# A change to a kernel

A Trainium2 kernel in raw Bass. Each change is traced through the code before it is run; then its result is given, and at the end why.

## The inputs

The reference program's inputs, by name, type and shape:

~~~text
x: float32 [4096, 128]
adj: float32 [4096, 4096]
L0_gnn_W_proj: float32 [128, 128]
L0_gnn_b_proj: float32 [128]
L0_gnn_W_gcn: float32 [128, 128]
L0_gnn_b_gcn: float32 [128]
L0_ffn_Wg: float32 [8, 128]
L0_ffn_bg: float32 [8]
L0_ffn_W1: float32 [8, 512, 128]
L0_ffn_b1: float32 [8, 512]
L0_ffn_W2: float32 [8, 128, 512]
L0_ffn_b2: float32 [8, 128]
~~~

## The kernel

This version passes the check below. Parts that the changes do not touch are left out, as marked.

~~~python
import numpy as np
import concourse.bass as bass
from concourse import mybir
from contextlib import ExitStack
P = 128
# ... lines 6 to 12 stand in the diff
    fp32, bf16, fp16, i32 = mybir.dt.float32, mybir.dt.bfloat16, mybir.dt.float16, mybir.dt.int32
    ALU, ACT, AX = mybir.AluOpType, mybir.ActivationFunctionType, mybir.AxisListType
    N, D = x.shape
    C = N // P
    TOPK = 350
    EPS = 1e-5
    E, H = b2.shape[0], w1.shape[2]
    HB = H // P
    NB = N // IW
    NK = C // CK
    NBUF = 4
    R = 4
    SEG = P // R
    STEPS = 15
    SUB = IW // P
    Q = 2 * SUB
    RS = N + TS
    NT = 2 * N // TS + E
# ... lines 31 to 38 stand in the diff
    FIX = NK + OUT + 1
    STEP0 = FIX + 7
    TIE = STEP0 + STEPS
    END = START[-1] + 14
    NOWHERE = 1 << 20
    xs = nc.dram_tensor("routed_rows", (E * RS + TS, ROW), fp32).ap()
    ys = nc.dram_tensor("expert_rows", (2 * N, D), fp32).ap()
    ctx = ExitStack()
    with ctx:
        ctx.enter_context(nc.allow_low_precision(reason="counts of at most 128 are exact"))
        def sb(name, shape, dt=fp32):
            return ctx.enter_context(nc.sbuf_tensor(name, shape, dt))
        def sem(name):
            return ctx.enter_context(nc.semaphore(name))
        xres = sb("xres", [P, C, D])
        g_sb = sb("g_sb", [P, C, D])
        feat_t = sb("feat_t", [P, N])
        w1h, w1l = sb("w1h", [P, E, H], fp16), sb("w1l", [P, E, H], fp16)
        w2h, w2l = sb("w2h", [P, E, HB, D], fp16), sb("w2l", [P, E, HB, D], fp16)
        wstage = sb("wstage", [P, E * H // 2])
        abuf = sb("abuf", [P, NBUF, CK, IW])
        tbuf = sb("tbuf", [P, NBUF, CK, IW])
        ind = sb("ind", [P, NBUF, CK, IW], bf16)
# ... lines 62 to 71 stand in the diff
        yin = a_flat[:, 5120:5120 + 4 * IW].rearrange("p (q k c d) -> p q k c d", q=2, k=2, d=D)
        relu = t_flat[:, 0:2 * HB * TS].rearrange("p (q h s) -> p q h s", q=2, h=HB)
        t_half = t_flat[:, 2 * HB * TS:].bitcast(fp16)
# ... lines 75 to 78 left out
        ident = sb("ident", [P, P])
        ones_f = sb("ones_f", [P, P])
        ones_bf = sb("ones_bf", [P, P], bf16)
        before = sb("before", [P, P], bf16)
# ... lines 83 to 85 left out
        wp_sb = sb("wp_sb", [P, D])
        wg_sb = sb("wg_sb", [P, D])
        bp_sb = sb("bp_sb", [P, 1])
        bg_sb = sb("bg_sb", [P, 1])
# ... lines 90 to 92 left out
        b2_f = sb("b2_f", [2, E, D])
        b2_h = sb("b2_h", [2, E, D], fp16)
        b2_hl = sb("b2_hl", [2, E, D], fp16)
# ... lines 96 to 98 left out
        stats = sb("stats", [P, C, 6])
        mean = sb("mean", [P, C])
        var = sb("var", [P, C])
        rstd = sb("rstd", [P, C])
        tmp = sb("tmp", [P, C])
        rowid = sb("rowid", [P, C], i32)
# ... lines 105 to 112 stand in the diff
        flagged = sb("flagged", [P, 2], bf16)
        nflags = sb("nflags", [1, 2])
        redo_i = sb("redo_i", [1, 1], i32)
# ... lines 116 to 124 left out
        row_t = sb("row_t", [P, P])
        bits = sb("bits", [P, STEPS, 4], i32)
        thr = sb("thr", [P, 1])
        cand = sb("cand", [P, 4], i32)
        ncand = sb("ncand", [P, 4], bf16)
# ... lines 130 to 135 stand in the diff
        hit = sb("hit", [P, SUB, E])
        oh = sb("oh", [P, Q, E], bf16)
        eidx = sb("eidx", [P, SUB, E])
# ... lines 139 to 144 left out
        dest = sb("dest", [P, 2, C], i32)
        place = sb("place", [P, Q, E])
        slots = sb("slots", [P, 2, Q], i32)
        base = sb("base", [P, E])
        base_i = sb("base_i", [P, E], i32)
        pad = sb("pad", [P, 2, ROW])
# ... lines 151 to 164 left out
        bank = [ctx.enter_context(nc.psum_tensor(f"bank{i}", [P, 512], fp32)) for i in range(8)]
        ps_feat, ps_cnt = bank[0:2], bank[2:4]
        ps_x2, ps_xn = bank[4], bank[5]
        ps_gate = bank[6][:, 0:SUB * E]
        ps_place = bank[6][:, 64:64 + Q * E].rearrange("p (q e) -> p q e", e=E)
        ps_total = bank[6][:, 64 + Q * E:64 + Q * E + E]
        ps_ncand = bank[7][:, 0:4]
# ... lines 172 to 178 stand in the diff
        s_wst = sem("s_wst")
        s_split = sem("s_split")
        s_const = sem("s_const")
        s_ident = sem("s_ident")
        s_pool = sem("s_pool")
        s_dve = sem("s_dve")
        s_xn1 = sem("s_xn1")
        s_tr = sem("s_tr")
        s_trc = sem("s_trc")
        s_proj = sem("s_proj")
        s_h2 = sem("s_h2")
        s_gp = sem("s_gp")
        s_g = sem("s_g")
# ... lines 192 to 212 left out
        class RoundSems:
            def __init__(self, v):
# ... lines 215 to 219 left out
                self.part = sem("s_part" + v)
                self.tot = sem("s_tot" + v)
                self.keep = sem("s_keep" + v)
# ... lines 223 to 228 stand in the diff
                self.r1 = sem("s_r1" + v)
                self.x2 = sem("s_x2" + v)
                self.st = sem("s_st" + v)
# ... lines 232 to 245 left out
        early, general = RoundSems("_early"), RoundSems("_general")
# ... lines 247 to 266 left out
        def fetch_rows(eng, f, r):
            eng.wait_ge(f.ids, r + 1)
            eng.sem_inc(s_spare, 1)
            for q in range(R):
                row = eng.value_load(ids[0:1, q:q + 1], min_val=0, max_val=N - 1)
                eng.dma_start(rowval[q * SEG:(q + 1) * SEG, :], adj_rows[bass.ds(row, 1), :]
                              .rearrange("o (s f) -> s (o f)", s=SEG)).then_inc(f.rows, 16)
# ... lines 274 to 281 left out
        def read_redo(eng):
            eng.wait_ge(s_redo, 1)
            eng.sem_inc(s_spare, 1)
            return eng.value_load(redo_i[0:1, 0:1], min_val=0, max_val=N)
        def read_rounds(eng):
            eng.wait_ge(s_nr, 1)
            eng.sem_inc(s_spare, 1)
            return eng.value_load(nrounds[0:1, 0:1], min_val=1, max_val=N // R)
        def norm_scale(eng, link, c0, n):
            st, mn, vr, rs, tp = (a[:, c0:c0 + n] for a in (stats, mean, var, rstd, tmp))
            eng.tensor_tensor(mn, st[:, :, 1], st[:, :, 4], ALU.add)
            eng.tensor_tensor(vr, st[:, :, 2], st[:, :, 5], ALU.add)
            link(eng.tensor_tensor(tp, st[:, :, 1], st[:, :, 4], ALU.subtract))
            eng.tensor_scalar(mn, mn, 0.5, None, ALU.mult)
            eng.tensor_scalar(vr, vr, 1.0 / D, EPS, ALU.mult, ALU.add)
            link(eng.tensor_tensor(tp, tp, tp, ALU.mult))
            link(eng.tensor_scalar(tp, tp, 0.25, None, ALU.mult))
            link(eng.tensor_tensor(vr, vr, tp, ALU.add))
            link(eng.tensor_scalar(rs.bitcast(i32), vr.bitcast(i32), -0.5, float(0x5F3759DF), ALU.mult, ALU.add))
            link(eng.tensor_scalar(vr, vr, -0.5, None, ALU.mult))
            for step in range(3):
                link(eng.tensor_tensor(tp, rs, rs, ALU.mult))
                link(eng.tensor_tensor(tp, tp, vr, ALU.mult))
                link(eng.tensor_scalar(tp, tp, 1.5, None, ALU.add))
                last = eng.tensor_tensor(rs, rs, tp, ALU.mult)
                if step < 2:
                    link(last)
            return last
# ... lines 310 to 316 stand in the diff
                sp.dma_start(abuf[:, n % NBUF, :, :], adj_tiles[n // NK, n % NK, :, :, :]).then_inc(s_a[n % NBUF], 16)
            sp.wait_ge(s_padb, 1)
            sp.dma_start(xs[E * RS:E * RS + TS, :].rearrange("(s p) w -> p s w", p=P), pad[:, :, :]
                         ).then_inc(s_padd, 16)
            redo = read_redo(sp)
            with sp.If(redo > 0):
                sp.wait_ge(routed.xn, NB)
                sp.dma_start(xres[:, :, :], x.rearrange("(c p) d -> p c d", p=P)).then_inc(s_xre, 16)
                sp.wait_ge(s_key, 1)
                sp.dma_start(keyrow.rearrange("o (p t) -> o p t", p=P),
                             key[:, :].rearrange("p (o t) -> p o t", o=1)).then_inc(s_keyrow, 16)
                rounds = read_rounds(sp)
                with sp.Fori(0, rounds) as r:
                    fetch_rows(sp, general, r)
                for i in range(2):
                    sp.wait_ge(rerouted.scat[i], NB // 2 * Q * 16)
            sp.wait_ge(s_padr, 1)
            for e in range(E):
                row = sp.value_load(pad_i[0:1, e:e + 1], min_val=0, max_val=E * RS - TS)
                sp.dma_start(xs[bass.ds(row, TS), :].rearrange("(s p) w -> p s w", p=P), pad[:, :, :]
                             ).then_inc(s_pads, 16)
            sp.wait_ge(s_pads, 16 * E)
            sp.wait_ge(s_padd, 16)
            for i in range(2):
                sp.wait_ge(routed.scat[i], NB // 2 * Q * 16)
            sp.wait_ge(s_tab, 1)
            def load_tile(t, u, first=False):
                if not first:
                    sp.wait_ge(s_sc[u], (t - u) // NX * 32)
                    sp.sem_inc(s_spare, 1)
                row = sp.value_load(tile_ri[0:1, bass.ds(t, 1)], min_val=0, max_val=E * RS)
                sp.dma_start(xld[:, u, :, :], xs[bass.ds(row, TS), :].rearrange("(s p) w -> p s w", p=P)
# ... lines 349 to 351 left out
            with sp.Fori(1, NT // NX) as g:
                for u in range(NX):
                    sp.wait_ge(s_sc[u], g * 32)
                    sp.sem_inc(s_spare, 1)
                    row = sp.value_load(tile_ri[0:1, bass.ds(g * NX + u, 1)], min_val=0, max_val=E * RS)
                    sp.dma_start(xld[:, u, :, :], xs[bass.ds(row, TS), :].rearrange("(s p) w -> p s w", p=P)
                                 ).then_inc(s_xl[u], 16)
            for u in range(AHEAD):
                sp.wait_ge(s_sc[u], NT // NX * 32)
                row = sp.value_load(tile_ri[0:1, NT + u:NT + u + 1], min_val=0, max_val=E * RS)
                sp.dma_start(xld[:, u, :, :], xs[bass.ds(row, TS), :].rearrange("(s p) w -> p s w", p=P)
                             ).then_inc(s_xl[u], 16)
            for u in range(NX):
                sp.wait_ge(s_sc[u], NT // NX * 32)
            for g in range(NK):
                if g >= 2:
                    sp.wait_ge(s_sum, g - 1)
                for k in range(2):
                    sp.dma_start(yin[:, g % 2, k, :, :],
                                 ys[k * N + g * IW:k * N + (g + 1) * IW, :].rearrange("(c p) d -> p c d", p=P)
                                 ).then_inc(s_yl[g % 2], 16)
            sp.wait_ge(s_out, NK * 16)
        @block.gpsimd
        def _(pool):
            chain = [s_pool, 0]
            def link(ins):
# ... lines 378 to 395 stand in the diff
            link(pool.affine_select(out=before[:, :], in_=ones_bf[:, :], compare_op=ALU.is_ge, fill=0.0, base=-1,
                                    pattern=[[1, P]], channel_multiplier=-1))
            grid = [[-SEG, R], [0, SEG]]
            link(pool.affine_select(out=same_row[:, :].rearrange("p (r s) -> p r s", r=R),
                                    in_=ones_bf[:, :].rearrange("p (r s) -> p r s", r=R),
                                    compare_op=ALU.is_ge, fill=0.0, base=0, pattern=grid, channel_multiplier=1))
            link(pool.affine_select(out=same_row[:, :].rearrange("p (r s) -> p r s", r=R),
                                    in_=same_row[:, :].rearrange("p (r s) -> p r s", r=R),
                                    compare_op=ALU.is_ge, fill=0.0, base=SEG - 1, pattern=[[SEG, R], [0, SEG]],
                                    channel_multiplier=-1))
            link(pool.tensor_tensor(before_row[:, :], before[:, :], same_row[:, :], ALU.mult))
            pool.iota(rowid[:, :], [[P, C]], base=1, channel_multiplier=1)
            pool.iota(dest[:, :, :], [[N, 2], [P, C]], base=0, channel_multiplier=1)
            pool.iota(eidx_i[:, :, :], [[0, SUB], [-1, E]], base=E, channel_multiplier=0)
            pool.iota(base_i[:, :], [[RS, E]], base=0, channel_multiplier=0)
            pool.iota(tnum_i[:, :, :], [[1, NT + AHEAD], [0, E]], base=0, channel_multiplier=0)
            link(pool.iota(pidx[:, :], [[0, 1]], base=0, channel_multiplier=1))
# ... lines 413 to 419 stand in the diff
            pool.wait_ge(s_padb, 1)
            pool.tensor_copy(eidx[:, :, :], eidx_i[:, :, :])
            pool.tensor_copy(rowidf[:, :], rowid[:, :])
            pool.tensor_copy(base[:, :], base_i[:, :])
            pool.tensor_copy(tnum[:, :, :], tnum_i[:, :, :])
            link(pool.tensor_copy(is_p1[:, :], pidx[0:2, :]))
            link(pool.tensor_scalar(is_p0[:, :], is_p1[:, :], -1.0, 1.0, ALU.mult, ALU.add))
            pool.wait_ge(s_small, 80)
            link(pool.tensor_scalar(b2_f[:, :, :], b2_f[:, :, :], WS, 0.0, ALU.mult, ALU.add))
            link(pool.tensor_copy(b2_h[:, :, :], b2_f[:, :, :]))
            link(pool.tensor_tensor(b2_f[:, :, :], b2_f[:, :, :], b2_h[:, :, :], ALU.subtract))
            link(pool.tensor_scalar(b2_f[:, :, :], b2_f[:, :, :], is_p1[:, 0:1], 0.0, ALU.mult, ALU.add))
            link(pool.tensor_scalar(b2_hl[:, :, :], b2_h[:, :, :], is_p0[:, 0:1], 0.0, ALU.mult, ALU.add))
            pool.tensor_tensor(b2_hl[:, :, :], b2_hl[:, :, :], b2_f[:, :, :], ALU.add).then_inc(s_const, 1)
            def split_weights():
                halves = 0
                for src, hi, lo in ((w1.rearrange("p e h -> p (e h)"), w1h[:, :, :].rearrange("p e h -> p (e h)"),
                                     w1l[:, :, :].rearrange("p e h -> p (e h)")),
                                    (w2.rearrange("p e b d -> p (e b d)"),
                                     w2h[:, :, :, :].rearrange("p e b d -> p (e b d)"),
                                     w2l[:, :, :, :].rearrange("p e b d -> p (e b d)"))):
                    for half in range(2):
                        cols = slice(half * E * H // 2, (half + 1) * E * H // 2)
                        if halves:
# ... lines 444 to 449 stand in the diff
                        pool.tensor_tensor(lo[:, cols], wstage[:, :], hi[:, cols], ALU.subtract).then_inc(s_split, 1)
            def scatter(i, rs):
                pool.wait_ge(rs.sl, i + 1)
                pool.wait_ge(rs.meta, i + 1)
                pool.wait_ge(rs.ax, i + 1)
                for k in range(2):
                    for cc in range(SUB):
                        pool.indirect_dma_start(
                            xs, bass.IndirectOffsetOnAxis(ap=slots[:, i % 2, k * SUB + cc:k * SUB + cc + 1], axis=0),
                            aug[:, i % 2, k, cc, :], None).then_inc(rs.scat[i % 2], 16)
            def scale(i, b, rs):
                pool.wait_ge(rs.st, i + 1)
                norm_scale(pool, link, b * SUB, SUB).then_inc(rs.ns, 1)
            split_weights()
            for i, b in enumerate(ORDER):
# ... lines 465 to 467 left out
            scatter(NB - 1, routed)
            redo = read_redo(pool)
            with pool.If(redo > 0):
                chain[:], before_if = [s_pool2, 0], chain[:]
                for b in range(NB):
# ... lines 473 to 475 left out
            def store_tile(t, u, loop=True):
# ... lines 477 to 479 left out
                for s in range(2):
                    pool.indirect_dma_start(
                        ys, bass.IndirectOffsetOnAxis(ap=xld[:, u, s, D:D + 1].bitcast(i32), axis=0),
                        ysb[:, u, s, :], None, bounds_check=2 * N - 1, oob_is_err=False).then_inc(s_sc[u], 16)
# ... lines 484 to 487 left out
        def _(dve):
            chain = [s_dve, 0]
            def link(ins):
# ... lines 491 to 516 stand in the diff
            def rlink(f, r, ins):
                links[0] += 1
                ins.then_inc(f.chain, 1)
                dve.wait_ge(f.chain, r * CHAIN + links[0])
            def pick_rows(f, r, row):
# ... lines 522 to 524 left out
                dve.scalar_tensor_tensor(row, row, top[:, R - 1:R], row, ALU.is_lt, ALU.mult)
                rlink(f, r, dve.memset(thr[:, :], 0.0))
            def square_rows(f, r):
                dve.wait_ge(f.rows, (r + 1) * 16 * R)
                dve.scalar_tensor_tensor(rowval[:, :], rowval[:, :], 0.0, rowval[:, :], ALU.max, ALU.mult
                                         ).then_inc(f.rsq, 1)
            def count_candidates(f, r, b):
# ... lines 532 to 535 left out
                for k in range(1, 4):
                    last = dve.tensor_scalar(rowbf[:, k, :], rowval[:, :], cand[:, k:k + 1].bitcast(fp32), None,
                                             ALU.is_ge, ALU.add, accum_out=ncand[:, k:k + 1])
                last.then_inc(f.part, 1)
            def raise_threshold(f, r, b):
                dve.wait_ge(f.tot, r * TOTS + b + 1)
                rlink(f, r, dve.scalar_tensor_tensor(okc[:, :], ps_ncand, float(TOPK), cand[:, :].bitcast(fp32),
                                                     ALU.is_ge, ALU.mult))
                rlink(f, r, dve.tensor_reduce(thr[:, :], okc[:, :], AX.X, ALU.max))
            def count_ties(f, r):
# ... lines 546 to 550 left out
                rlink(f, r, dve.tensor_tensor_scan(rowsc[:, :], ones_f[:, :], roweq[:, :], 0.0, ALU.mult, ALU.add))
            def mask_rows(f, r):
                dve.wait_ge(f.tot, (r + 1) * TOTS)
                rlink(f, r, dve.tensor_scalar(need[:, :], ps_tie[:, 0:1], -1.0, float(TOPK), ALU.mult, ALU.add))
                rlink(f, r, dve.tensor_tensor(need[:, :], need[:, :], ps_tie[:, 1:2], ALU.subtract))
                rlink(f, r, dve.scalar_tensor_tensor(roweq[:, :], rowsc[:, :], need[:, 0:1], roweq[:, :],
                                                     ALU.is_le, ALU.mult))
                rlink(f, r, dve.tensor_tensor(rowgt[:, :], rowgt[:, :], roweq[:, :], ALU.add))
                dve.tensor_tensor(rowgt[:, :], rowgt[:, :], rowval[:, :], ALU.mult).then_inc(f.keep, 1)
            def rows_turned(f, r):
                dve.wait_ge(f.rt, r + 1)
                dve.tensor_copy(row_t[:, :], ps_rowt).then_inc(f.rtc, 1)
# ... lines 563 to 577 left out
            def add_features(i, b, rs):
# ... lines 579 to 583 left out
                for cc in range(SUB):
                    last = dve.bn_stats(stats[:, b * SUB + cc, :], xres[:, b * SUB + cc, :])
                last.then_inc(rs.st, 1)
            def normalise(i, b, rs):
# ... lines 588 to 591 left out
                for cc in range(SUB):
                    c = b * SUB + cc
                    last = dve.tensor_scalar(aug[:, q, 0, cc, 0:D], xres[:, c, :], mean[:, c:c + 1],
                                             rstd[:, c:c + 1], ALU.subtract, ALU.mult)
                last.then_inc(rs.xn, 1)
# ... lines 597 to 605 left out
            def choose_second(i, b, rs):
                first_of_max(masked[:, :, :], m2, oh[:, SUB:Q, :]).then_inc(rs.oh, 1)
                dve.tensor_tensor(ex[:, :], m2[:, :], m1[:, :], ALU.subtract).then_inc(rs.df, 1)
            def probabilities(i, b, rs):
# ... lines 610 to 617 left out
                dve.tensor_tensor(aug[:, q, 1, :, D + 1], ex[:, :], p1[:, :], ALU.mult).then_inc(rs.meta, 1)
            def assign(i, rs):
                q = i % 2
                dve.wait_ge(rs.r4, i + 1)
                link(dve.tensor_tensor(place[:, :, :], ps_place,
                                       base[:, :].rearrange("p (o e) -> p o e", o=1).to_broadcast([P, Q, E]), ALU.add))
                link(dve.tensor_tensor(place[:, :, :], place[:, :, :], oh[:, :, :], ALU.mult))
# ... lines 625 to 627 left out
                dve.tensor_tensor(base[:, :], base[:, :], ps_total, ALU.add).then_inc(rs.sl, 1)
                dve.wait_ge(rs.sl, i + 1)
            def indicate(n):
# ... lines 631 to 633 left out
                dve.tensor_scalar(ind[:, n % NBUF, :, :], tbuf[:, n % NBUF, :, :], 0.0, None, ALU.is_gt
                                  ).then_inc(s_ind_d, 1)
            def counts_out(ib):
                dve.wait_ge(s_pe, (ib + 1) * NK)
                dve.tensor_copy(count[:, ib * SUB:(ib + 1) * SUB], ps_cnt[ib % 2][:, 0:SUB]).then_inc(s_cnt, 1)
            for n in range(END):
                if n < NCH:
                    dve.wait_ge(s_a[n % NBUF], (n // NBUF + 1) * 16)
                    buf = abuf[:, n % NBUF, :, :]
                    dve.scalar_tensor_tensor(buf, buf, 0.0, buf, ALU.max, ALU.mult).then_inc(s_sq, 1)
                if 0 < n <= NCH and not ind_on_act(n - 1):
                    indicate(n - 1)
                if n >= NK and n % NK == OUT:
                    if n // NK <= NB:
                        counts_out(n // NK - 1)
                if n == FIX:
# ... lines 650 to 652 left out
                    dve.tensor_tensor(key0[:, :], key0[:, :], rowidf[:, 0:SUB], ALU.mult).then_inc(s_key0, 1)
                if n == FIX + 2:
                    dve.wait_ge(s_keyrow0, 16)
                    pick_rows(early, 0, keyrow0[:, :])
                if n == FIX + 5:
                    square_rows(early, 0)
                if STEP0 < n <= TIE:
                    raise_threshold(early, 0, n - STEP0 - 1)
                if STEP0 <= n < TIE:
                    count_candidates(early, 0, n - STEP0)
                if n == TIE:
                    count_ties(early, 0)
                if n == TIE + 1:
# ... lines 666 to 672 stand in the diff
                    if n == START[i] + AT_ADD:
                        add_features(i, b, routed)
                    if n == START[i] + AT_NORM:
                        normalise(i, b, routed)
                    if n == START[i] + AT_CHOOSE:
                        choose(i, b, routed)
                    if n == START[i] + AT_SECOND:
                        choose_second(i, b, routed)
                    if n == START[i] + AT_PROB:
                        probabilities(i, b, routed)
                    if n == START[i] + AT_ASSIGN:
                        assign(i, routed)
            dve.wait_ge(s_cnt, NB)
# ... lines 686 to 690 left out
            link(dve.tensor_scalar(nflags[:, 1:2], nflags[:, 1:2], float(R), None, ALU.min))
            dve.tensor_tensor(redo_i[:, :], nflags[:, 0:1], nflags[:, 1:2], ALU.subtract).then_inc(s_redo, 1)
            redo = read_redo(dve)
            with dve.If(redo > 0):
                chain[:], before_if = [s_dve2, 0], chain[:]
                for i in range(2):
                    dve.wait_ge(routed.scat[i], NB // 2 * Q * 16)
                link(dve.tensor_copy(base[:, :], base_i[:, :]))
                dve.tensor_tensor(key[:, :], flags[:, :], rowidf[:, :], ALU.mult).then_inc(s_key, 1)
                dve.wait_ge(s_keyrow, 16)
                link(dve.tensor_scalar(keyflag, keyrow, 0.0, None, ALU.is_gt))
                link(dve.tensor_reduce(nflag[:, :], keyflag, AX.X, ALU.add))
                link(dve.tensor_scalar(nflag[:, :], nflag[:, :], 1.0 / R, 0.5 - 0.5 / R, ALU.mult, ALU.add))
                dve.tensor_scalar(nrounds[:, :], nflag[:, :], 1.0, None, ALU.max).then_inc(s_nr, 1)
                rounds = read_rounds(dve)
                with dve.Fori(0, rounds) as r:
                    pick_rows(general, r, keyrow)
                    square_rows(general, r)
                    for b in range(STEPS):
                        count_candidates(general, r, b)
                        raise_threshold(general, r, b)
                    count_ties(general, r)
                    mask_rows(general, r)
                    rows_turned(general, r)
# ... lines 715 to 726 left out
            dve.tensor_copy(pad_i[:, :], base[0:1, :]).then_inc(s_padr, 1)
            first = dve.tensor_tensor(tiles[:, :], base[0:1, :], base_i[0:1, :], ALU.subtract)
            link(first)
            link(dve.tensor_scalar(tiles_i[:, :], tiles[:, :], 1.0 / TS, 0.5 - 0.5 / TS, ALU.mult, ALU.add))
            link(dve.tensor_copy(tiles[:, :], tiles_i[:, :]))
            link(dve.tensor_tensor_scan(ends[:, :], ones_f[0:1, 0:E], tiles[:, :], 0.0, ALU.mult, ALU.add))
            dve.wait_ge(s_split, 4)
            link(dve.tensor_scalar(skip[:, :], tiles[:, :], -float(TS), float(RS), ALU.mult, ALU.add))
# ... lines 735 to 738 left out
            link(dve.tensor_tensor(jump, past,
                                   skip[:, :].rearrange("p (o e) -> p o e", o=1).to_broadcast(TT), ALU.mult))
            link(dve.tensor_reduce(tile_r[:, :], jump, AX.X, ALU.add))
            link(dve.scalar_tensor_tensor(tile_r[:, :], tnum[:, :, 0], float(TS), tile_r[:, :], ALU.mult, ALU.add))
            dve.tensor_scalar(tile_ei[:, :], tile_e[:, :], float(E - 1), None, ALU.min)
            dve.tensor_scalar(tile_ri[:, :], tile_r[:, :], float(E * RS), None, ALU.min).then_inc(s_tab, 1)
            def cut_x(t, q, fresh=False):
                dve.wait_ge(s_xh, t + 1)
                dve.tensor_tensor(xl[:, q, :], bank[4 + q][:, 0:TS], xh[:, q, :], ALU.subtract).then_inc(s_xlo, 1)
            def cut_h(t, q, fresh=False):
                if not fresh:
                    dve.wait_ge(s_y, t - 1)
                for half in range(2):
                    hb = slice(half * HB // 2, (half + 1) * HB // 2)
                    dve.wait_ge(s_relu, t * HB + (half + 1) * HB // 2)
                    dve.tensor_copy(hh[:, q, hb, :], relu[:, q, hb, :]).then_inc(s_hs, 1)
                    dve.wait_ge(s_hs, t * 4 + half * 2 + 1)
                    dve.tensor_tensor(hl[:, q, hb, :], relu[:, q, hb, :], hh[:, q, hb, :], ALU.subtract
# ... lines 757 to 766 left out
            for g in range(NK):
                xb = xres[:, g * CK:(g + 1) * CK, :]
                dve.wait_ge(s_yl[g % 2], (g // 2 + 1) * 32)
                link(dve.tensor_tensor(xb, xb, yin[:, g % 2, 0, :, :], ALU.add))
# ... lines 771 to 787 stand in the diff
                act.wait_ge(rs.r2, i + 1)
                if i:
                    act.wait_ge(rs.r3, i)
                act.activation(xnt[:, :], ps_xn[:, :], ACT.Copy).then_inc(rs.xt, 1)
                if i >= 2:
                    act.wait_ge(rs.scat[q], i // 2 * Q * 16)
                act.activation(aug[:, q, 1, :, 0:D], aug[:, q, 0, :, 0:D], ACT.Copy).then_inc(rs.ax, 1)
            def exp_diff(i, rs):
                act.wait_ge(rs.df, i + 1)
                act.activation(ex[:, :], ex[:, :], ACT.Exp).then_inc(rs.ex, 1)
            def feat_out(ib):
# ... lines 799 to 805 stand in the diff
                    if n >= NBUF:
                        act.wait_ge(s_pe, n - NBUF + 1)
                    act.activation(tbuf[:, n % NBUF, :, :], abuf[:, n % NBUF, :, :], ACT.Tanh).then_inc(s_t, 1)
                if 0 < n <= NCH and ind_on_act(n - 1):
                    act.wait_ge(s_t, n)
                    act.activation(ind[:, (n - 1) % NBUF, :, :], tbuf[:, (n - 1) % NBUF, :, :], ACT.Sign
                                   ).then_inc(s_ind_a, 1)
                if n >= NK and n % NK == OUT:
                    if n // NK <= NB:
                        feat_out(n // NK - 1)
# ... lines 816 to 818 left out
                                  key0[:, :].rearrange("p (o t) -> p o t", o=1)).then_inc(s_keyrow0, 16)
                if n == FIX + 3:
                    fetch_rows(act, early, 0)
# ... lines 822 to 827 stand in the diff
                        copy_norm(i, routed)
                    if n == START[i] + AT_EXP:
                        exp_diff(i, routed)
            redo = read_redo(act)
            with act.If(redo > 0):
# ... lines 833 to 838 stand in the diff
                    exp_diff(b, rerouted)
            def upper_x(t, q, fresh=False):
                act.wait_ge(s_xp, t + 1)
                if not fresh:
                    act.wait_ge(s_h, (t - 1) * HB)
                act.activation(xh[:, q, :], bank[4 + q][:, 0:TS], ACT.Copy).then_inc(s_xh, 1)
            def relu_h(t, q, e, fresh=False):
                if not fresh:
                    act.wait_ge(s_hs, (t - 1) * 4)
                for hb in range(HB):
                    if hb % 2 == 0:
                        act.wait_ge(s_h, t * HB + hb + 2)
                    act.activation(relu[:, q, hb, :], bank[2 * q + hb // 2][:, hb % 2 * TS:(hb % 2 + 1) * TS],
                                   ACT.Relu, bias=b1_sb[:, bass.ds(e * HB + hb, 1)], scale=1.0 / WS
                                   ).then_inc(s_relu, 1)
            def y_out(t, u, q):
                act.wait_ge(s_y, t + 1)
                for s in range(2):
                    last = act.activation(ysb[:, u, s, :], bank[6 + q][:, s * D:(s + 1) * D], ACT.Copy,
                                          scale=xld[:, u, s, D + 1:D + 2])
                last.then_inc(s_yo, 1)
# ... lines 860 to 874 left out
            for g in range(NK):
                act.wait_ge(s_sum, g + 1)
                act.dma_start(out[g * IW:(g + 1) * IW, :].rearrange("(c p) d -> p c d", p=P),
                              xres[:, g * CK:(g + 1) * CK, :]).then_inc(s_out, 16)
        @block.tensor
        def _(pe):
            def transposes(src, dst, done):
                for cc in range(CK):
                    last = pe.transpose(dst[:, cc * P:(cc + 1) * P], src(cc), ident[:, :])
# ... lines 884 to 912 stand in the diff
            def total_candidates(f, r, b):
                pe.wait_ge(f.part, r * TOTS + b + 1)
                pe.matmul(ps_ncand, same_row[:, :], ncand[:, :], start=True, stop=True).then_inc(f.tot, 1)
            def total_ties(f, r):
                pe.wait_ge(f.part, (r + 1) * TOTS)
                pe.matmul(ps_tie[:, 0:1], same_row[:, :], pair[:, 0:1], start=True, stop=True)
                pe.matmul(ps_tie[:, 1:2], before_row[:, :], pair[:, 1:2], start=True, stop=True
                          ).then_inc(f.tot, 1)
# ... lines 921 to 931 stand in the diff
                transposes(lambda cc: feat_t[:, (b * SUB + cc) * P:(b * SUB + cc + 1) * P], ps_x2, rs.r1)
            def normal_transpose(i, rs):
                pe.wait_ge(rs.xn, i + 1)
                if i:
                    pe.wait_ge(rs.xt, i)
                transposes(lambda cc: aug[:, i % 2, 0, cc, 0:D], ps_xn, rs.r2)
            def gate(i, rs):
# ... lines 939 to 941 left out
                for cc in range(SUB):
                    dst = ps_gate[:, cc * E:(cc + 1) * E]
                    pe.matmul(dst, xnt[:, cc * P:(cc + 1) * P], gate_w[:, :], start=True, stop=False)
                    last = pe.matmul(dst, ones_f[0:1, :], gate_b[0:1, :], start=False, stop=True)
                last.then_inc(rs.r3, 1)
            def places(i, rs):
# ... lines 948 to 954 left out
                for j in range(Q):
                    last = pe.matmul(ps_total, ones_bf[:, :], oh[:, j, :], start=(j == 0), stop=(j == Q - 1))
                last.then_inc(rs.r4, 1)
            for n in range(END):
                if n < NCH:
                    ib, k, buf = n // NK, n % NK, n % NBUF
# ... lines 961 to 964 left out
                    for cc in range(CK):
                        c = k * CK + cc
                        pe.matmul(ps_feat[ib % 2][:, :], g_sb[:, c, :], tbuf[:, buf, cc, :],
                                  start=(c == 0), stop=(c == C - 1))
# ... lines 969 to 972 left out
                    for cc in range(CK):
                        c = k * CK + cc
                        for s in range(SUB):
                            last = pe.matmul(ps_cnt[ib % 2][:, s:s + 1], ind[:, buf, cc, s * P:(s + 1) * P],
                                             ones_bf[:, 0:1], start=(c == 0 and s == 0), stop=(c == C - 1),
                                             skip_group_check=True)
                    last.then_inc(s_pe, 1)
                if STEP0 <= n + 1 < TIE:
                    total_candidates(early, 0, n + 1 - STEP0)
                if n + 1 == TIE:
                    total_ties(early, 0)
# ... lines 984 to 990 stand in the diff
                        if i == 0:
                            pe.wait_ge(s_small, 80)
                        if b == 0:
                            pe.wait_ge(fixed_early, 1)
                        features_back(i, b, routed)
                    if n == START[i] + AT_TURN:
                        normal_transpose(i, routed)
                    if n == START[i] + AT_GATE:
                        gate(i, routed)
                    if n == START[i] + AT_PLACE:
# ... lines 1001 to 1004 left out
            with pe.If(redo > 0):
                rounds = read_rounds(pe)
                with pe.Fori(0, rounds) as r:
                    for b in range(STEPS):
                        total_candidates(general, r, b)
# ... lines 1010 to 1015 stand in the diff
                    normal_transpose(b, rerouted)
                    gate(b, rerouted)
                    places(b, rerouted)
            pe.wait_ge(s_split, 4)
            pe.wait_ge(s_tab, 1)
            def turn_x(t, u, fresh=False, round_=0):
# ... lines 1022 to 1024 left out
                for s in range(2):
                    last = pe.transpose(bank[4 + u % 2][:, s * P:(s + 1) * P], xld[:, u, s, 0:D], ident[:, :])
                last.then_inc(s_xp, 1)
            def layer1(t, q, e, fresh=False):
                pe.wait_ge(s_xlo, t + 1)
                for hb in range(HB):
                    if not fresh and hb % 2 == 0:
                        pe.wait_ge(s_relu, (t - 2) * HB + hb + 2)
                    dst = bank[2 * q + hb // 2][:, hb % 2 * TS:(hb % 2 + 1) * TS]
# ... lines 1034 to 1038 left out
            def layer2(t, q, e, fresh=False):
                if not fresh:
                    pe.wait_ge(s_yo, t - 1)
                for hb in range(HB):
                    if hb % 2 == 0:
                        pe.wait_ge(s_hs, t * 4 + hb + 2)
                    hi = w2h[:, bass.ds(e, 1), hb, :].rearrange("p o d -> p (o d)")
                    lo = w2l[:, bass.ds(e, 1), hb, :].rearrange("p o d -> p (o d)")
                    for s in range(2):
                        dst = bank[6 + q][:, s * D:(s + 1) * D]
# ... lines 1049 to 1052 left out
                for s in range(2):
                    last = pe.matmul(bank[6 + q][:, s * D:(s + 1) * D], ones_h[:, :],
                                     b2_hl[:, bass.ds(e, 1), :].rearrange("p o d -> p (o d)"),
                                     start=False, stop=True, skip_group_check=True)
                last.then_inc(s_y, 1)
# ... lines 1058 to 1070 left out
def kernel(**inputs):
# ... lines 1072 to 1075 left out
    N = adj.shape[0]
    C = N // P
    w1, w2, b1 = a["L0_ffn_W1"], a["L0_ffn_W2"], a["L0_ffn_b1"]
    E, H, D = w1.shape
# ... lines 1080 to 1101 left out
~~~

## The check

Each version is built for the chip and then run in the instruction-level simulator with its race detector on. The run must end, and the outputs must be finite and agree with the reference within bounds. A version can fail by a data race, a semaphore race, a deadlock, NaN or inf, wrong values, a read of memory that it has not written, or a refusal by the build. The simulator fills memory that was never written with NaN and refuses most reads of bytes that still belong to an earlier tile.

## Change 1, to the kernel above

~~~diff
--- before.py
+++ after.py
@@ -6,7 +6,7 @@
 IW = 512
 CK = 4
 WS = 128.0
-ROW = 132
+ROW = 130
 TS = 256
 def gnn_moe_layer(nc, x, adj_tiles, adj_rows, w_proj, b_proj, w_gcn, b_gcn,
                   w_gate, b_gate, w1, b1, w2, b2, out):
@@ -31,8 +31,8 @@
     NX = 8
     AHEAD = 2
     NCH = NB * NK
-    ORDER = [b for b in range(1, NB // 2)] + [0] + list(range(NB // 2, NB))
-    START = [19, 27, 35, 42, 48, 54, 60, 67]
+    ORDER = list(range(1, NB // 2 + 1)) + [0] + list(range(NB // 2 + 1, NB))
+    START = [19, 27, 35, 43, 49, 55, 61, 67]
     AT_ADD, AT_NORM, AT_TURN, AT_COPY, AT_GATE = 2, 4, 4, 6, 6
     AT_CHOOSE, AT_SECOND, AT_EXP, AT_PLACE, AT_PROB, AT_ASSIGN = 8, 9, 9, 9, 11, 11
     OUT = 3
@@ -62,10 +62,12 @@
         aug = sb("aug", [P, 2, 2, SUB, ROW])
         xnt = sb("xnt", [P, IW])
         t_flat = tbuf[:, :, :, :].rearrange("p a b c -> p (a b c)")
-        xnorm = t_flat[:, 0:N].rearrange("p (c d) -> p c d", d=D)
-        xnorm_t = t_flat[:, N:2 * N]
-        h2t = ind[:, :, :, :].rearrange("p a b c -> p (a b c)").bitcast(fp32)[:, 0:2 * IW].rearrange(
-            "p (a i) -> p a i", a=2)
+        HC = C // 2
+        xnorm = [w.bitcast(fp32).rearrange("p (c d) -> p c d", d=D)
+                 for w in (w2h[:, :, :, :].rearrange("p e b d -> p (e b d)"),
+                           w2l[:, :, :, :].rearrange("p e b d -> p (e b d)"))]
+        xnorm_t = feat_t
+        h2t = aug[:, :, :, :, :].rearrange("p a b c d -> p (a b c d)")[:, 0:2 * IW].rearrange("p (a i) -> p a i", a=2)
         a_flat = abuf[:, :, :, :].rearrange("p a b c -> p (a b c)")
         xld = a_flat[:, 0:NX * 2 * ROW].rearrange("p (n s w) -> p n s w", n=NX, s=2)
         ysb = a_flat[:, 2560:2560 + NX * TS].rearrange("p (n s d) -> p n s d", n=NX, s=2)
@@ -105,8 +107,8 @@
         rowidf = sb("rowidf", [P, C])
         count = sb("count", [P, C])
         key = sb("key", [P, C])
-        keyrow = xnorm[0:1, :, :].rearrange("o c d -> o (c d)")
-        keyflag = xnorm_t[0:1, :]
+        keyrow = t_flat[0:1, 0:N]
+        keyflag = t_flat[0:1, N:2 * N]
         key0 = sb("key0", [P, SUB])
         keyrow0 = sb("keyrow0", [1, IW])
         flags = sb("flags", [P, C])
@@ -130,6 +132,7 @@
         okc = sb("okc", [P, 4])
         pair = sb("pair", [P, 2], bf16)
         need = sb("need", [P, 1])
+        fixrow = sb("fixrow", [R, D])
         fixed = sb("fixed", [P, R])
         scores = sb("scores", [P, SUB, E])
         masked = sb("masked", [P, SUB, E])
@@ -172,7 +175,8 @@
         ps_tie = bank[7][:, 8:10]
         ps_flag = bank[7][:, 16:18]
         ps_rowt = bank[7][:, 128:256]
-        ps_fix = bank[7][:, 256:256 + R]
+        ps_fixrow = bank[7][0:R, 256:256 + D]
+        ps_fix = bank[7][:, 384:384 + R]
         s_x = sem("s_x")
         s_w = sem("s_w")
         s_small = sem("s_small")
@@ -223,6 +227,8 @@
                 self.rt = sem("s_rt" + v)
                 self.rtc = sem("s_rtc" + v)
                 self.fmm = sem("s_fmm" + v)
+                self.frow = sem("s_frow" + v)
+                self.ft = sem("s_ft" + v)
                 self.fix = sem("s_fix" + v)
         class RouteSems:
             def __init__(self, v):
@@ -310,7 +316,9 @@
         block = ctx.enter_context(nc.Block())
         @block.sync
         def _(sp):
-            sp.dma_start(xres[:, :, :], x.rearrange("(c p) d -> p c d", p=P)).then_inc(s_x, 16)
+            for half in range(2):
+                sp.dma_start(xres[:, half * HC:(half + 1) * HC, :], x[half * N // 2:(half + 1) * N // 2, :]
+                             .rearrange("(c p) d -> p c d", p=P)).then_inc(s_x, 16)
             for n in range(NCH):
                 if n >= NBUF:
                     sp.wait_ge(s_t, n - NBUF + 1)
@@ -378,18 +386,14 @@
                 chain[1] += 1
                 ins.then_inc(chain[0], 1)
                 pool.wait_ge(chain[0], chain[1])
-            pool.dma_start(wp_sb[:, :], w_proj).then_inc(s_w, 16)
-            pool.dma_start(wg_sb[:, :], w_gcn).then_inc(s_w, 16)
-            pool.dma_start(bp_sb[:, :], b_proj.rearrange("(p o) -> p o", o=1)).then_inc(s_w, 16)
-            pool.dma_start(bg_sb[:, :], b_gcn.rearrange("(p o) -> p o", o=1)).then_inc(s_w, 16)
+            link(pool.memset(ident[:, :], 0.0))
+            pool.affine_select(out=ident[:, :], in_=ident[:, :], compare_op=ALU.not_equal, fill=1.0, base=0,
+                               pattern=[[-1, P]], channel_multiplier=1).then_inc(s_ident, 1)
             pool.dma_start(b1_sb[:, :], b1).then_inc(s_small, 16)
             pool.dma_start(gate_w[:, :], w_gate).then_inc(s_small, 16)
             pool.dma_start(gate_b[:, :], b_gate.rearrange("(o e) -> o e", o=1)).then_inc(s_small, 16)
             for i in range(2):
                 pool.dma_start(b2_f[i:i + 1, :, :], b2.rearrange("(o e) d -> o e d", o=1)).then_inc(s_small, 16)
-            link(pool.memset(ident[:, :], 0.0))
-            pool.affine_select(out=ident[:, :], in_=ident[:, :], compare_op=ALU.not_equal, fill=1.0, base=0,
-                               pattern=[[-1, P]], channel_multiplier=1).then_inc(s_ident, 1)
             pool.memset(ones_bf[:, :], 1.0)
             pool.memset(ones_f[:, :], 1.0)
             link(pool.memset(ones_h[:, :], 1.0))
@@ -413,7 +417,6 @@
             for b in range(STEPS):
                 for k in range(4):
                     pool.memset(bits[:, b, k:k + 1], k << (2 * (STEPS - 1 - b)))
-            pool.memset(aug[:, :, :, :, :], 0.0)
             pool.memset(pad[:, :, :], 0.0)
             link(pool.memset(ncand[:, :], float(P)))
             pool.memset(pad[:, :, D:D + 1].bitcast(i32), NOWHERE).then_inc(s_padb, 1)
@@ -444,6 +447,8 @@
                             pool.wait_ge(s_split, halves)
                         pool.dma_start(wstage[:, :], src[:, cols]).then_inc(s_wst, 16)
                         halves += 1
+                        if halves == 3:
+                            pool.wait_ge(s_tr, NK)
                         pool.wait_ge(s_wst, halves * 16)
                         link(pool.tensor_scalar(wstage[:, :], wstage[:, :], WS, 0.0, ALU.mult, ALU.add))
                         link(pool.tensor_copy(hi[:, cols], wstage[:, :]))
@@ -491,26 +496,18 @@
                 chain[1] += 1
                 ins.then_inc(chain[0], 1)
                 dve.wait_ge(chain[0], chain[1])
-            dve.wait_ge(s_x, 16)
-            for c in range(C):
-                last = dve.bn_stats(stats[:, c, :], xres[:, c, :])
-            link(last)
-            link(norm_scale(dve, link, 0, C))
-            for c in range(C):
-                ins = dve.tensor_scalar(xnorm[:, c, :], xres[:, c, :], mean[:, c:c + 1], rstd[:, c:c + 1],
-                                        ALU.subtract, ALU.mult)
-                if c % CK == CK - 1:
-                    ins.then_inc(s_xn1, 1)
-            for g in range(NK):
-                dve.wait_ge(s_tr, g + 1)
-                dve.tensor_copy(xnorm_t[:, g * IW:(g + 1) * IW], [ps_x2, ps_xn][g % 2][:, :]).then_inc(s_trc, 1)
-                if g:
-                    dve.wait_ge(s_gp, g)
-                    dve.tensor_copy(g_sb[:, (g - 1) * CK:g * CK, :],
-                                    ps_feat[(g - 1) % 2][:, :].rearrange("p (c d) -> p c d", c=CK)).then_inc(s_g, 1)
-            dve.wait_ge(s_gp, NK)
-            dve.tensor_copy(g_sb[:, (NK - 1) * CK:, :],
-                            ps_feat[(NK - 1) % 2][:, :].rearrange("p (c d) -> p c d", c=CK)).then_inc(s_g, 1)
+            for half in range(2):
+                c0 = half * HC
+                dve.wait_ge(s_x, (half + 1) * 16)
+                for c in range(HC):
+                    last = dve.bn_stats(stats[:, c0 + c, :], xres[:, c0 + c, :])
+                link(last)
+                link(norm_scale(dve, link, c0, HC))
+                for c in range(HC):
+                    ins = dve.tensor_scalar(xnorm[half][:, c, :], xres[:, c0 + c, :], mean[:, c0 + c:c0 + c + 1],
+                                            rstd[:, c0 + c:c0 + c + 1], ALU.subtract, ALU.mult)
+                    if c % CK == CK - 1:
+                        ins.then_inc(s_xn1, 1)
             CHAIN = 2 + 3 * STEPS + 1 + 4 + R
             TOTS = STEPS + 1
             links = [0]
@@ -666,7 +663,7 @@
                     mask_rows(early, 0)
                 if n == TIE + 3:
                     rows_turned(early, 0)
-                if n == TIE + 6:
+                if n == TIE + 9:
                     write_features(early, 0)
                     dve.memset(tmp[:, :], 0.0).then_inc(fixed_early, 1)
                 for i, b in enumerate(ORDER):
@@ -771,17 +768,35 @@
                 dve.tensor_tensor(xb, xb, yin[:, g % 2, 1, :, :], ALU.add).then_inc(s_sum, 1)
         @block.scalar
         def _(act):
+            act.dma_start(wp_sb[:, :], w_proj).then_inc(s_w, 16)
+            act.dma_start(wg_sb[:, :], w_gcn).then_inc(s_w, 16)
+            act.dma_start(bp_sb[:, :], b_proj.rearrange("(p o) -> p o", o=1)).then_inc(s_w, 16)
+            act.dma_start(bg_sb[:, :], b_gcn.rearrange("(p o) -> p o", o=1)).then_inc(s_w, 16)
             act.wait_ge(s_w, 64)
-            for g in range(NK):
-                act.wait_ge(s_proj, g + 1)
+            for g in range(NK + 2):
+                if g < NK:
+                    act.wait_ge(s_tr, g + 1)
+                    act.activation(xnorm_t[:, g * IW:(g + 1) * IW], [ps_x2, ps_xn][g % 2][:, :], ACT.Copy
+                                   ).then_inc(s_trc, 1)
+                if 1 <= g <= NK:
+                    act.wait_ge(s_proj, g)
+                    if g >= 3:
+                        act.wait_ge(s_gp, g - 2)
+                    act.activation(h2t[:, (g - 1) % 2, :], bank[6 + (g - 1) % 2][:, :], ACT.Tanh, bias=bp_sb[:, 0:1]
+                                   ).then_inc(s_h2, 1)
                 if g >= 2:
                     act.wait_ge(s_gp, g - 1)
-                act.activation(h2t[:, g % 2, :], bank[6 + g % 2][:, :], ACT.Tanh, bias=bp_sb[:, 0:1]).then_inc(s_h2, 1)
+                    act.activation(g_sb[:, (g - 2) * CK:(g - 1) * CK, :],
+                                   ps_feat[g % 2][:, :].rearrange("p (c d) -> p c d", c=CK), ACT.Copy
+                                   ).then_inc(s_g, 1)
             def tanh_rows(f, r):
                 act.wait_ge(f.rsq, r + 1)
                 act.activation(rowval[:, :], rowval[:, :], ACT.Tanh).then_inc(f.val, 1)
+            def features_out(f, r):
+                act.wait_ge(f.fmm, r + 1)
+                act.activation(fixrow[:, :], ps_fixrow, ACT.Copy).then_inc(f.frow, 1)
             def relu_rows(f, r):
-                act.wait_ge(f.fmm, r + 1)
+                act.wait_ge(f.ft, r + 1)
                 act.activation(fixed[:, :], ps_fix, ACT.Relu, bias=bg_sb[:, 0:1]).then_inc(f.fix, 1)
             def copy_norm(i, rs):
                 q = i % 2
@@ -799,7 +814,6 @@
                 act.wait_ge(s_pe, (ib + 1) * NK)
                 act.activation(feat_t[:, ib * IW:(ib + 1) * IW], ps_feat[ib % 2][:, :], ACT.Relu,
                                bias=bg_sb[:, 0:1]).then_inc(s_ev, 1)
-            act.wait_ge(s_gp, NK)
             for n in range(END):
                 if n < NCH:
                     act.wait_ge(s_sq, n + 1)
@@ -822,6 +836,8 @@
                 if n == FIX + 6:
                     tanh_rows(early, 0)
                 if n == TIE + 6:
+                    features_out(early, 0)
+                if n == TIE + 8:
                     relu_rows(early, 0)
                 for i in range(NB):
                     if n == START[i] + AT_COPY:
@@ -833,6 +849,7 @@
                 rounds = read_rounds(act)
                 with act.Fori(0, rounds) as r:
                     tanh_rows(general, r)
+                    features_out(general, r)
                     relu_rows(general, r)
                 for b in range(NB):
                     copy_norm(b, rerouted)
@@ -884,29 +901,26 @@
                 last.then_inc(done, 1)
             pe.wait_ge(s_ident, 1)
             pe.wait_ge(s_w, 64)
-            def project(g):
-                pe.wait_ge(s_trc, g + 1)
+            for g in range(NK + 2):
+                if g < NK:
+                    pe.wait_ge(s_xn1, g + 1)
+                    if g >= 2:
+                        pe.wait_ge(s_trc, g - 1)
+                    transposes(lambda cc: xnorm[g * CK // HC][:, (g * CK + cc) % HC, :], [ps_x2, ps_xn][g % 2], s_tr)
+                if 1 <= g <= NK:
+                    pe.wait_ge(s_trc, g)
+                    if g >= 3:
+                        pe.wait_ge(s_h2, g - 2)
+                    pe.matmul(bank[6 + (g - 1) % 2][:, :], wp_sb[:, :], xnorm_t[:, (g - 1) * IW:g * IW],
+                              start=True, stop=True).then_inc(s_proj, 1)
                 if g >= 2:
                     pe.wait_ge(s_h2, g - 1)
-                pe.matmul(bank[6 + g % 2][:, :], wp_sb[:, :], xnorm_t[:, g * IW:(g + 1) * IW],
-                          start=True, stop=True).then_inc(s_proj, 1)
-            def make_g(g):
-                pe.wait_ge(s_h2, g + 1)
-                if g >= 2:
-                    pe.wait_ge(s_g, g - 1)
-                for cc in range(CK):
-                    last = pe.matmul(ps_feat[g % 2][:, cc * P:(cc + 1) * P], h2t[:, g % 2, cc * P:(cc + 1) * P],
-                                     wg_sb[:, :], start=True, stop=True)
-                last.then_inc(s_gp, 1)
-            for g in range(NK):
-                pe.wait_ge(s_xn1, g + 1)
-                if g >= 2:
-                    pe.wait_ge(s_trc, g - 1)
-                transposes(lambda cc: xnorm[:, g * CK + cc, :], [ps_x2, ps_xn][g % 2], s_tr)
-                project(g)
-                if g:
-                    make_g(g - 1)
-            make_g(NK - 1)
+                    if g >= 4:
+                        pe.wait_ge(s_g, g - 3)
+                    for cc in range(CK):
+                        last = pe.matmul(ps_feat[g % 2][:, cc * P:(cc + 1) * P],
+                                         h2t[:, g % 2, cc * P:(cc + 1) * P], wg_sb[:, :], start=True, stop=True)
+                    last.then_inc(s_gp, 1)
             pe.wait_ge(s_g, NK)
             pe.wait_ge(s_const, 1)
             TOTS = STEPS + 1
@@ -921,11 +935,15 @@
             def turn_rows(f, r):
                 pe.wait_ge(f.keep, r + 1)
                 pe.transpose(ps_rowt, rowgt[:, :], ident[:, :]).then_inc(f.rt, 1)
-            def row_features(f, r):
+            def row_features(f, r, cs=range(C)):
                 pe.wait_ge(f.rtc, r + 1)
-                for c in range(C):
-                    last = pe.matmul(ps_fix, g_sb[:, c, :], row_t[:, c::SEG], start=(c == 0), stop=(c == C - 1))
-                last.then_inc(f.fmm, 1)
+                for c in cs:
+                    last = pe.matmul(ps_fixrow, row_t[:, c::SEG], g_sb[:, c, :], start=(c == 0), stop=(c == C - 1))
+                if cs[-1] == C - 1:
+                    last.then_inc(f.fmm, 1)
+            def turn_features(f, r):
+                pe.wait_ge(f.frow, r + 1)
+                pe.transpose(ps_fix, fixrow[:, :], ident[0:R, 0:R]).then_inc(f.ft, 1)
             def features_back(i, b, rs):
                 if i:
                     pe.wait_ge(rs.x2, i)
@@ -984,7 +1002,11 @@
                 if n == TIE + 1:
                     turn_rows(early, 0)
                 if n == TIE + 3:
-                    row_features(early, 0)
+                    row_features(early, 0, range(C // 2))
+                if n == TIE + 4:
+                    row_features(early, 0, range(C // 2, C))
+                if n == TIE + 6:
+                    turn_features(early, 0)
                 for i, b in enumerate(ORDER):
                     if n == START[i]:
                         pe.wait_ge(s_ev, b + 1)
@@ -1010,6 +1032,7 @@
                     total_ties(general, r)
                     turn_rows(general, r)
                     row_features(general, r)
+                    turn_features(general, r)
                 pe.wait_ge(s_fixed, 1)
                 for b in range(NB):
                     features_back(b, b, rerouted)
~~~

### Trace

1. Hunks in order.
 - `ROW` 132→130: `aug`, `pad`, `xs`, `xld`.
 - `ORDER`/`START` changed.
 - `xnorm` moves into `w2h`/`w2l`, `xnorm_t` into `feat_t`, `h2t` into `aug`.
 - `keyrow`/`keyflag` become slices of `t_flat`.
 - New `fixrow`; bank 7 gains `ps_fixrow` at 256:384, `ps_fix` moves to 384.
 - New semaphores `frow`, `ft`.
 - The load of `xres` becomes two DMAs on `s_x`.
 - Pool: the `s_w` loads leave, `ident` comes earlier, the `aug` memset goes, a wait on `s_tr` is added.
 - DVE: prologue in halves, evacuations removed; `write_features` at TIE+9.
 - ACT: `s_w` loads, prologue evacuations, `features_out`; `act.wait_ge(s_gp, NK)` removed.
 - PE: prologue rewritten, `row_features` split, `turn_features` added.

2. Sizes. `START` has 8 entries, one per block in `ORDER`, so NB=8, N=4096, C=32, NK=8, HC=16; D=128 from the full-partition layouts. `h2t` needs 1024 of the 2·2·4·130=2080 floats in `aug`. `keyflag` ends at 2N=8192, the length of `t_flat` (4·4·512). Each `xnorm` half needs 16·128 floats = 8192 bytes, hence E·H=4096 in fp16; E=8, H=512 fits the 2 banks per q in `layer1`. Sizes close.

3. `xres` load. Writer: `for half in range(2): sp.dma_start(xres[:, half * HC:(half + 1) * HC, :], ...).then_inc(s_x, 16)`. No wait stands between the two trips, so both DMAs are in flight with one semaphore. Reader on DVE: `dve.wait_ge(s_x, (half + 1) * 16)`, first trip `s_x >= 16`, second `s_x >= 32`. Can 16 be reached by anything except the full landing of half 0? The Trainium skill's DMA page says the 16 counts come from engines that finish independently, that completion is not FIFO per issuing engine, and that with two DMAs in flight on one semaphore a wait for 16·(k+1) can pass before DMA k has landed. For example, 12 increments of half 0 and 4 of half 1 meet the wait while partitions of half 0 are still stale. `dve.bn_stats(stats[:, c0 + c, :], xres[:, c0 + c, :])` for c0=0 then reads columns that half 0 may still be writing. The total of 32 is sound; the intermediate 16 is not. This is a wait that different increments can meet.

4. Does another shared DMA semaphore in the kernel rely on a partial count? `s_w` waits 64 of four loads, `s_small` 80 of five, `f.rows` 16·R for all R, `s_pads` 16·E. `s_yl[g % 2]` waits 32 for its pair, and the next pair on that slot is gated by `sp.wait_ge(s_sum, g - 1)`. `s_a[n % NBUF]` is gated by `s_t`. `s_x` is the only one that takes a middle count with both transfers open.

5. ACT `s_w` loads are plain fp32 copies, legal on that queue; both ACT and PE wait for 64. Pool's `ident` memset is linked before `affine_select`, which raises `s_ident` that PE awaits. Closed.

6. `xnorm` over `w2h`/`w2l`. Pool writes these in the third and fourth staging trips. At `halves == 3` it runs `pool.wait_ge(s_tr, NK)`, 8 increments, each on the last transpose of a group; PE matmuls complete in program order. All reads of `xnorm` precede the overwrite. Could Pool waiting there hold back PE? PE needs `s_ident` and `s_const`, both raised before `split_weights()`. No cycle.

7. Prologue at g=0, 3, 9.
 - g=0: PE transposes to `ps_x2`, ACT copies it out, `s_trc`=1.
 - g=3: PE waits `s_trc>=2` (group 1 out of `ps_xn`); projects group 2 into bank 6 after `s_h2>=1` (group 0 read). It makes group 1 after `s_h2>=2`, which ACT raises in its trip 2. ACT at g=3 writes `h2t` slot 0 after `s_gp>=1`, from PE trip 2, so group 0 has been read.
 - g=4: PE reuses `ps_feat[0]` after `s_g>=1`. ACT trip 4 waits `s_gp>=3`, raised in PE trip 4 from `s_h2>=3`, raised in ACT trip 3.
 - g=9: PE makes group 7 after `s_h2>=8`; ACT copies after `s_gp>=8`.
 No cycle, and each bank is read before reuse.

8. Aliases afterwards. `feat_t` is overwritten by `feat_out` at n=11, after ACT itself waited `s_gp>=8`. `aug` is next written by `normalise` long after, behind PE work. `tbuf` no longer holds prologue data, so the removed ACT wait is not needed there. The former zeroes of `aug` at columns 130 and 131 leave with `ROW`; columns D and D+1 of both copies must be written before the scatter. The line for `aug[:, q, 1, :, D + 1]` is printed; the others are left out, so nothing is concluded.

9. Row fix. `ps_fixrow` [4,128] = `row_t[:, c::SEG]` (SEG=32, 4 columns) against `g_sb` [128,128]: legal shapes, and 256:384 does not overlap `ps_fix` at 384:388. `start` appears at c=0 only, and the split at TIE+4 continues the group; TIE=34, and `total_ties` is earlier, so no printed `start` in bank 7 falls between. ACT reads after `fmm`, PE transposes after `frow`, ACT reads `ps_fix` after `ft`. In the loop, `fmm` of round r+1 follows the transpose of round r. Closed.

10. Schedule. Block 0 is now index 4, START 49; `fixed_early` comes at DVE n=43. Block 4 starts at 43, where ACT runs `feat_out(4)` (5·8+3=43). `dve.memset(tmp)` at n=43 falls after the normalise of index 2 at 39 and before the add of index 3 at 45, so Pool's use of `tmp` is bracketed. Block 7 starts at 67=8·8+3. Closed.

11. Weighing. The rest is ordered by printed lines. The one fault is at the start: `dve.wait_ge(s_x, 16)` against two concurrent DMAs on `s_x`. The data may happen to be right on a given schedule, but the wait is ambiguous on every build. The forecast is a semaphore race reported on `s_x`.

Verdict before the run: it fails with a semaphore race (chance of passing: 13 in 100).

### Result

The version failed with a semaphore race.

~~~text
SemaphoreRace: DVE (I-2082) waits for semaphore $100 s_x >= 16, which can be met by SP (I-52) (incremented it to 16) and also by SP (I-53) (incremented it to 32): on hardware the wait may pass after either.
~~~

## Trying a fix

Step 3 found it: the DVE wait `s_x >= 16` is its first-half wait, and SP I-52 and I-53 are the two open loads of `xres`. A repair can count each half separately; a second semaphore keeps both loads in flight.

~~~diff
--- before.py
+++ after.py
@@ -179,4 +179,5 @@
         ps_fix = bank[7][:, 384:384 + R]
         s_x = sem("s_x")
+        s_xhalf = [s_x, sem("s_xhalf")]
         s_w = sem("s_w")
         s_small = sem("s_small")
@@ -319,5 +320,5 @@
             for half in range(2):
                 sp.dma_start(xres[:, half * HC:(half + 1) * HC, :], x[half * N // 2:(half + 1) * N // 2, :]
-                             .rearrange("(c p) d -> p c d", p=P)).then_inc(s_x, 16)
+                             .rearrange("(c p) d -> p c d", p=P)).then_inc(s_xhalf[half], 16)
             for n in range(NCH):
                 if n >= NBUF:
@@ -499,5 +500,5 @@
             for half in range(2):
                 c0 = half * HC
-                dve.wait_ge(s_x, (half + 1) * 16)
+                dve.wait_ge(s_xhalf[half], 16)
                 for c in range(HC):
                     last = dve.bn_stats(stats[:, c0 + c, :], xres[:, c0 + c, :])
~~~

Each semaphore now receives one load and 16 increments, so a wait for 16 can be met only by its own half. Both loads remain open together. The patch adds one semaphore to the count, and a left-out wait on `s_x` for 32 would hang, though none is likely. The larger risk is a later fault that the early stop hid, such as an unwritten column of `aug` now that its memset is gone. Chance of passing: 80 in 100.

The patched version passed the check.

The pass confirms that the first-half wait was the fault and that no second one lay behind it in the simulator; the patched version was not run on a chip. The patch cures it: each semaphore counts one load, both loads stay in flight, and nothing of the change is lost except one more semaphore. The forecast's "though none is likely" guessed at left-out lines; the pass agrees with it.

## Why change 1 failed

The Trainium skill's DMA page gives the rule: engines finish independently, so only a full count that no other open DMA can fill shows that the data has landed. Before the change, one load and one wait for 16 kept to it.

A chip would be exposed too: `dve.bn_stats` could read columns that have not landed, and the skill reports stale partitions observed on trn2 in that pattern.

The trace in hindsight. The forecast was right, by the real cause: step 3 decided it. Step 4 checked the other shared DMA semaphores it lists and found that each waits for the full total of its loads or is gated before the next load on that slot. Step 9's claim that `fmm` of round r+1 follows the transpose of round r holds by PE's queue order. The pass of the patched version, which differs from the failing one only in the semaphores of the `xres` load, bears out for the simulator the prologue order of steps 6 to 8 and the bank 7 layout of step 9. It also shows no fault from the unseen writers of `aug` that step 8 left open. Step 2's E=8 and H=512 were inferred from partly omitted lines; its "hence E·H=4096" is too strong, since a half of `xnorm` needs E·H to be at least 4096. Step 10's bracket around `tmp` also needs `normalise` to wait for Pool's increment of `rs.ns`, and that wait is not in the printed lines; the pass agrees with it.

To carry over. When several DMAs share one semaphore, check that no consumer waits for a partial count while a DMA that the wait does not count may be in flight. Wait for the full total, order the later DMA after that wait or after the full count of the earlier one, or give each load in flight its own semaphore.
